# A change to a kernel

A Trainium2 kernel in raw Bass for eight cores. Each change is traced through the code before it is run; then its result is given, and at the end why.

## The inputs

The reference program's inputs, by name, type and shape, before any split over the cores:

~~~text
x: float32 [32, 128, 128]
ctx_1024: float32 [32, 77, 128]
g_xattn: float32 [2]
g_ffn: float32 [2]
L0_xattn_Wq: float32 [128, 128]
L0_xattn_Wkv: float32 [128, 256]
L0_xattn_Wo: float32 [128, 128]
L0_xattn_bo: float32 [128]
L0_ffn_W_enc: float32 [128, 256]
L0_ffn_b_enc: float32 [256]
L0_ffn_W_s2c: float32 [256, 64]
L0_ffn_b_s2c: float32 [64]
L0_ffn_Wr: float32 [64, 8]
L0_ffn_br: float32 [8]
L0_ffn_W1: float32 [8, 64, 128]
L0_ffn_b1: float32 [8, 128]
L0_ffn_W2: float32 [8, 128, 64]
L0_ffn_b2: float32 [8, 64]
L0_ffn_W_c2s: float32 [64, 256]
L0_ffn_b_c2s: float32 [256]
L0_ffn_W_dec: float32 [256, 128]
L0_ffn_b_dec: float32 [128]
L0_ffn_ln_g: float32 [128]
L0_ffn_ln_b: float32 [128]
L1_xattn_Wq: float32 [128, 128]
L1_xattn_bq: float32 [128]
L1_xattn_Wk: float32 [128, 128]
L1_xattn_bk: float32 [128]
L1_xattn_Wv: float32 [128, 128]
L1_xattn_bv: float32 [128]
L1_ffn_Wg: float32 [8, 128]
L1_ffn_routing_bias: float32 [8]
L1_ffn_W1: float32 [8, 341, 128]
L1_ffn_W2: float32 [8, 341, 128]
L1_ffn_W3: float32 [8, 128, 341]
L1_ffn_Ws1: float32 [341, 128]
L1_ffn_Ws2: float32 [341, 128]
L1_ffn_Ws3: float32 [128, 341]
~~~

## The kernel

This version passes the check below. Parts that the changes do not touch are left out, as marked.

~~~python
from contextlib import ExitStack
import numpy as np
import concourse.bass as bass
from concourse import mybir
CORES = 8
BATCHES, T, S, D = 32, 128, 77, 128
B = BATCHES // CORES
NB = 2
G = B // NB
GT = NB * T
AT, AS = B * T, B * S
HEADS = 16
HD = D // HEADS
NQ = 4
QUADS = HEADS // NQ
QR = NQ * HD
# ... lines 17 to 46 left out
RING = 8
PARTS = 4
W3_ORDER = (PARTS - 1, *range(PARTS - 1))
SMALL = [("ws", at[0], at[1], to) for at, to in (
    ((0, 512), 0), ((512, 1024), 512), ((WS["c2s"][0], NS_COLS), WK["c2s"][0]))]
PIECES = SMALL + [(w, i * W1C // PARTS, (i + 1) * W1C // PARTS, i * W1C // PARTS) for w, order in (
    ("w1", range(PARTS)), ("w2", range(PARTS)), ("w3", W3_ORDER)) for i in order]
PIECE = max(b - a for _, a, b, _ in PIECES)
class Signal:
    def __init__(self, sem, per):
        self.sem, self.per = sem, per
    def upto(self, g, k=None):
        return g * self.per + (self.per if k is None else k)
class Norm:
    def __init__(self, signal, sb, name, groups, n, tile, *stages):
        self.n, self.tile = n, tile
# ... lines 63 to 69 stand in the diff
    def mean(self, g, t):
        return self.mv[:, g * self.n + t, 0:1]
    def inverse(self, g, t):
        return self.work[:, 2, g * self.n + t:g * self.n + t + 1]
    def vector_stat(self, nc, g, t):
        nc.vector.bn_stats(self.stats[:, g * self.n + t, :], self.tile(g, t)).then_inc(self.steps.sem, 1)
    def vector_moment(self, nc, dve, g, t):
        dve.wait_ge(self.steps.sem, self.steps.upto(g, t + 1))
        nc.vector.bn_aggr(self.mv[:, g * self.n + t, :], self.stats[:, g * self.n + t, :]).then_inc(self.steps.sem, 1)
    def vector_moments(self, nc, dve, g):
        for t in range(self.n):
            self.vector_stat(nc, g, t)
        for t in range(self.n):
            self.vector_moment(nc, dve, g, t)
    def pool_inverse(self, nc, pool, g, exponent):
        v, y = (self.work[:, k, g * self.n:(g + 1) * self.n] for k in (0, 2))
        pool.wait_ge(self.steps.sem, self.steps.upto(g, 2 * self.n))
        nc.gpsimd.tensor_scalar(v, self.mv[:, g * self.n:(g + 1) * self.n, 1], 1.0, EPS, ALU.mult, ALU.add)\
# ... lines 88 to 93 stand in the diff
            nc.vector.tensor_scalar(out[:, t, :], self.tile(g, t), self.mean(g, t), self.inverse(g, t),
                                    ALU.subtract, ALU.mult).then_inc(self.rows.sem, 1)
    def tensor_turn(self, nc, pe, g, bank, rows, ident):
        for t in range(self.n):
            pe.wait_ge(self.rows.sem, self.rows.upto(g, t + 1))
            last = nc.tensor.transpose(bank[:, t * D:(t + 1) * D], rows[:, t, :], ident)
        last.then_inc(self.turned.sem, 1)
    def scalar_full(self, nc, act, g, bank, out):
        act.wait_ge(self.turned.sem, self.turned.upto(g))
        nc.scalar.copy(out, bank[:, 0:self.n * T]).then_inc(self.full.sem, 1)
    def scalar_high(self, nc, act, g, bank, high):
        act.wait_ge(self.turned.sem, self.turned.upto(g))
        nc.scalar.copy(high, bank[:, 0:self.n * T]).then_inc(self.high.sem, 1)
    def vector_low(self, nc, dve, g, bank, high, low):
        dve.wait_ge(self.high.sem, self.high.upto(g))
        nc.vector.tensor_tensor(low, bank[:, 0:self.n * T], high.bitcast(F32), ALU.subtract).then_inc(self.low.sem, 1)
# ... lines 110 to 112 left out
def unfold_step(nc, dve, unfold, made, g, step, t, v):
# ... lines 114 to 118 left out
    if step == "halve":
        last = nc.vector.tensor_scalar(v, t, -0.5, 0.5, ALU.mult, ALU.add)
# ... lines 121 to 124 left out
    else:
        last = nc.vector.tensor_tensor(t, t, t, ALU.mult)
    last.then_inc(unfold.sem, 1)
class Router:
    def __init__(self, signal, sb, name, k, tri, ident, extra, by_tanh):
# ... lines 130 to 143 left out
        self.steps = signal(f"{name}_steps", 9)
# ... lines 145 to 148 left out
        self.turned = signal(f"{name}_turned", 1)
# ... lines 150 to 152 left out
    def vector_logits(self, nc, dve, g, bank, bias):
        if g:
            dve.wait_ge(self.steps.sem, self.steps.upto(g - 1))
            dve.wait_ge(self.ranks.sem, self.ranks.upto(g - 1))
        nc.vector.tensor_tensor(self.lg[:, :, :], bank[:, 0:NB * E0].rearrange("p (t e) -> p t e", e=E0),
                                bias.rearrange("p (o e) -> p o e", o=1).to_broadcast([T, NB, E0]), ALU.add)\
            .then_inc(self.logits.sem, 1)
    def vector_shift(self, nc, dve, g):
        own = self.lg.rearrange("p t (e o) -> p t e o", o=1).to_broadcast([T, NB, E0, E0])
        other = self.lg.rearrange("p t (o e) -> p t o e", o=1).to_broadcast([T, NB, E0, E0])
        dve.wait_ge(self.logits.sem, self.logits.upto(g))
        nc.vector.tensor_reduce(self.top[:, :], self.lg[:, :, :], AX.X, ALU.max).then_inc(self.steps.sem, 1)
        nc.vector.tensor_tensor(self.eq[:, :, :, :], other, own, ALU.is_equal).then_inc(self.compared.sem, 1)
        nc.vector.tensor_tensor(self.gr[:, :, :, :], other, own, ALU.is_gt).then_inc(self.compared.sem, 1)
        dve.wait_ge(self.steps.sem, self.steps.upto(g, 1))
        nc.vector.tensor_tensor(self.d[:, :, :], self.lg[:, :, :], self.wide(self.top), ALU.subtract)\
            .then_inc(self.steps.sem, 1)
    def scalar_exp(self, nc, act, g):
        act.wait_ge(self.steps.sem, self.steps.upto(g, 2))
        if self.by_tanh:
            nc.scalar.activation(self.ex[:, :, :], self.d[:, :, :], ACT.Tanh, scale=TANH_SCALE).then_inc(self.exp.sem, 1)
# ... lines 174 to 178 left out
    def vector_step(self, nc, dve, g, i):
        if i in UNFOLD_STEPS:
            unfold_step(nc, dve, self.unfold, self.exp, g, i, self.ex[:, :, :], self.d[:, :, :])
        elif i == 0:
# ... lines 183 to 185 left out
            nc.vector.tensor_tensor(eq, eq, tri, ALU.mult).then_inc(self.ranks.sem, 1)
# ... lines 187 to 190 left out
        elif i == 2:
            dve.wait_ge(self.ranks.sem, self.ranks.upto(g))
            nc.vector.tensor_reduce(self.rank[:, :, :], self.gr[:, :, :, :], AX.X, ALU.add).then_inc(self.steps.sem, 1)
        elif i == 3:
            dve.wait_ge(self.steps.sem, self.steps.upto(g, 3))
# ... lines 196 to 199 left out
            nc.vector.scalar_tensor_tensor(out=self.em[:, :, :], in0=self.rank[:, :, :], scalar=self.k - 0.5,
                                           in1=self.ex[:, :, :], op0=ALU.is_lt, op1=ALU.mult).then_inc(self.steps.sem, 1)
        elif i == 4:
            dve.wait_ge(self.steps.sem, self.steps.upto(g, 4))
            nc.vector.tensor_reduce(self.tot[:, :], self.em[:, :, :], AX.X, ALU.add).then_inc(self.steps.sem, 1)
        elif i == 5:
            dve.wait_ge(self.steps.sem, self.steps.upto(g, 5))
            nc.vector.reciprocal(self.tot[:, :], self.tot[:, :]).then_inc(self.steps.sem, 1)
        elif i == 6:
            dve.wait_ge(self.steps.sem, self.steps.upto(g, 6))
            if g:
                dve.wait_ge(self.turned.sem, self.turned.upto(g - 1))
            nc.vector.tensor_tensor(self.d[:, :, :], self.em[:, :, :], self.wide(self.tot), ALU.mult)\
                .then_inc(self.steps.sem, 1)
            nc.vector.tensor_tensor(self.parts[:, :, 0:E0].bitcast(F32R), self.em[:, :, :], self.wide(self.tot), ALU.mult)\
                .then_inc(self.steps.sem, 1)
        else:
            n = self.n
            dve.wait_ge(self.steps.sem, self.steps.upto(g, 8))
            nc.vector.tensor_tensor(self.parts[:, :, n:n + E0].bitcast(F32R), self.d[:, :, :], self.parts[:, :, 0:E0],
                                    ALU.subtract).then_inc(self.steps.sem, 1)
    def tensor_turn(self, nc, pe, g, bank):
        pe.wait_ge(self.steps.sem, self.steps.upto(g))
        for t in range(NB):
            last = nc.tensor.transpose(bank[:, t * T:(t + 1) * T], self.parts[:, t, :], self.ident)
        last.then_inc(self.turned.sem, 1)
    def scalar_keep(self, nc, act, g, bank, out):
        act.wait_ge(self.turned.sem, self.turned.upto(g))
# ... lines 228 to 237 left out
def build(nc, x_d, ctxt_d, gates_d, wa_d, rows_d, const_d, ws_d, wf_d, wl_d, sel0_d, sel1_d, w1_d, w2_d, w3_d, out_d):
    with ExitStack() as ctx:
        def sb(name, shape, dt=F32):
            return ctx.enter_context(nc.sbuf_tensor(name, shape, dt))
        def signal(name, per=1):
            return Signal(ctx.enter_context(nc.semaphore(name)), per)
# ... lines 244 to 264 left out
        def wcol(name, i=0, n=None, rows=128):
            a, b = WF[name]
            return wf[0:rows, a:b] if n is None else wf[0:rows, a + i * n:a + (i + 1) * n]
# ... lines 268 to 282 left out
        zeroed = signal("zeroed")
        exponent_set = signal("exponent_set")
        sel0_zeroed, parts_zeroed, sel1_zeroed, rows_zeroed = (
            signal("sel0_zeroed"), signal("parts_zeroed", 2), signal("sel1_zeroed"), signal("rows_zeroed", 2))
        idle_ready = signal("idle_ready")
        half_b = sb("half_b", [128, 4])
        gl = sb("gl", [128, 2, D])
        f_xn = sb("f_xn", [T, G, NB, D])
        f_xt = sb("f_xt", [D, G, GT])
        te, tm = sb("te", [128, 2, GT]), sb("tm", [128, 2, GT])
        half_w = sb("half_w", [128, 2 * 2 * M0 + 2 * D])
        ones = sb("ones", [128, 128])
        idle = sb("idle", [128, 512], BF16)
        c_bias, dec_row = sb("c_bias", [128, 1]), sb("dec_row", [128, D])
        c32 = sb("c32", [128, GT])
        cs = sb("cs", [128, G, GT], F32R)
# ... lines 299 to 305 stand in the diff
        halves, gl_ready = signal("halves", 2), signal("gl_ready")
        bias_made, bias_ready = signal("bias_made"), signal("bias_ready", 2)
        enc_made, enc_tanh = signal("enc_made"), signal("enc_tanh", 2)
        c_made, c_full, c_high, c_ready, l_made = (signal(n) for n in ("c_made", "c_full", "c_high", "c_ready", "l_made"))
        z_made, g_made, r_ready, hp_ready, y_made = (
            signal(n, E0) for n in ("z_made", "g_made", "r_ready", "hp_ready", "y_made"))
        ys_high, ys_ready, m_made, d_made = (signal(n) for n in ("ys_high", "ys_ready", "m_made", "d_made"))
        m_tanh, dn_ready, f_bias, f_done = signal("m_tanh", 2), signal("dn_ready", NB), signal("f_bias"), signal("f_done", NB)
        bqs, bvt = sb("bqs", [128, 1]), sb("bvt", [128, D])
        kt, v1 = sb("kt", [D, AS]), sb("v1", [S, AT])
# ... lines 316 to 322 stand in the diff
        small_ready = signal("small_ready", 4)
        k1_made, k1_ready, v1_made, v1_ready = (signal(n) for n in ("k1_made", "k1_ready", "v1_made", "v1_ready"))
        q1_made, q1_ready, s_made, s_top, ss1_ready, ex1_ready, ex1_tanh = (
            signal(n) for n in ("q1_made", "q1_ready", "s_made", "s_top", "ss1_ready", "ex1_ready", "ex1_tanh"))
        ex1_halved, ex1_inverse, ex1_unfold = (signal(n) for n in ("ex1_halved", "ex1_inverse", "ex1_unfold"))
        tot_steps, p_turned, pt_ready, o_made, a_bias = (
            signal("tot_steps", 3), signal("p_turned"), signal("pt_ready"), signal("o_made"), signal("a_bias"))
        a_done, l1_made = signal("a_done", NB), signal("l1_made")
        h1_made, h2_made, gate_made, si_ready, ab_ready, ag_ready, ah_ready, al_ready, down_made = (
            signal(n, CH) for n in ("h1_made", "h2_made", "gate_made", "si_ready", "ab_ready", "ag_ready", "ah_ready",
                                    "al_ready", "down_made"))
        al_last = signal("al_last")
        od_ready, od_turned, x_out, stored = signal("od_ready"), signal("od_turned"), signal("x_out"), signal("stored", 16)
        a0_norm = Norm(signal, sb, "a0_norm", 1, B, lambda g, t: x[:, t, :], "rows")
        x_turned, xt_ready = signal("x_turned"), signal("xt_ready")
        k_made, kcs, kf_ready, kb_ready = signal("k_made", 2), signal("kcs", 2), signal("kf_ready"), signal("kb_ready", NQ - 1)
# ... lines 339 to 366 left out
        with ExitStack() as l1:
# ... lines 368 to 372 left out
            a_xn, b_xn = sb1("a_xn", [T, NB, D]), sb1("b_xn", [T, NB, D])
# ... lines 374 to 417 left out
        with nc.Block() as block:
            @block.sync
            def _(sp_):
# ... lines 421 to 440 left out
                for g in range(G):
# ... lines 442 to 444 left out
                sp_.wait_ge(stored.sem, 16 * G)
            @block.gpsimd
            def _(pool):
# ... lines 448 to 457 left out
                def ffn_bias(g):
                    pool.wait_ge(gl_ready.sem, 1)
                    pool.wait_ge(f_norm.rows.sem, f_norm.rows.upto(g))
                    nc.gpsimd.tensor_tensor(xh_of(g), xh_of(g), gl[:, 1:2, :].to_broadcast([T, NB, D]), ALU.add)\
                        .then_inc(f_bias.sem, 1)
                def attention_bias(g):
                    pool.wait_ge(small_ready.sem, 4)
                    pool.wait_ge(a_norm.rows.sem, a_norm.rows.upto(g))
# ... lines 466 to 480 left out
                nc.gpsimd.memset(sel0[:, :].bitcast(F32), 0.0).then_inc(sel0_zeroed.sem, 1)
                nc.gpsimd.memset(router0.parts[:, :, :], 0.0).then_inc(parts_zeroed.sem, 1)
                nc.gpsimd.memset(router1.parts[:, :, :], 0.0).then_inc(parts_zeroed.sem, 1)
                pool.wait_ge(sel0_zeroed.sem, 1)
                nc.gpsimd.dma_start(sel0[0:2 * E0, :], sel0_d.bitcast(F32R)).then_inc(sel0_in.sem, 16)
                pool.wait_ge(zeroed.sem, 3)
                nc.gpsimd.memset(vx[:, :, :, HD:HD + 1], 1.0).then_inc(zeroed.sem, 1)
                pool.wait_ge(exponent_set.sem, 1)
                a0_norm.pool_inverse(nc, pool, 0, exponent)
                pool.wait_ge(zeroed.sem, 4)
                pool.wait_ge(v_part.sem, 2)
                nc.gpsimd.tensor_tensor(vx_parts[:, :, :, 2, 0:HD], vr1.rearrange(heads, b=B, h=HEADS),
                                        vx_parts[:, :, :, 1, 0:HD], ALU.subtract).then_inc(v_third.sem, 1)
                pool.wait_ge(v_third.sem, 1)
                for u in range(UNITS):
# ... lines 496 to 504 stand in the diff
                        nc.gpsimd.memset(sel1[:, :].bitcast(F32), 0.0).then_inc(sel1_zeroed.sem, 1)
                ffn_bias(0)
                after_attention0(pool)
                pool.wait_ge(sel1_zeroed.sem, 1)
                nc.gpsimd.dma_start(sel1[0:2 * (E1 + 1), :], sel1_d.bitcast(F32R)).then_inc(sel1_in.sem, 16)
                piece_low_(small)
                ffn_bias(1)
                for i in range(small + 1, small + 3):
                    piece_low_(i)
# ... lines 514 to 519 stand in the diff
                b_norm.pool_inverse(nc, pool, 0, exponent)
                d_norm.pool_inverse(nc, pool, 1, exponent)
                for i in range(after_w2 - 2, after_w2 + 2):
                    piece_low_(i)
                for n in range(G * CH - LAST):
# ... lines 525 to 530 stand in the diff
                        piece_low_(after_w2 + 2)
                    if n == 8:
                        piece_low_(after_w2 + 3)
                    if n == 5:
                        attention_bias(1)
            @block.scalar
            def _(act):
                def exps(u):
                    act.wait_ge(t_full.sem, u + 1)
                    if u >= 2:
                        act.wait_ge(p2_ready.sem, u - 1)
                    nc.scalar.activation(p32[:, u % 2, :], bank_t[u % 2][0:S, :], ACT.Exp)
                    if u >= 4:
                        act.wait_ge(pv_done.sem, u - 3)
                    nc.scalar.activation(p1[:, u % 4, :], bank_t[u % 2][0:S, :], ACT.Exp).then_inc(p1_ready.sem, 1)
                def turned(b):
                    act.wait_ge(on_turned.sem, b + 1)
                    nc.scalar.copy(ot[:, b % 2, :], bank_w[:, 0:T]).then_inc(ot_ready.sem, 1)
# ... lines 549 to 554 stand in the diff
                    act.wait_ge(enc_made.sem, g + 1)
                    if g == 0:
                        act.wait_ge(halves.sem, 2)
                    if g:
                        act.wait_ge(c_made.sem, g)
                    for i in range(2):
                        nc.scalar.activation(te[:, i, :], bank_f[g][:, i * GT:(i + 1) * GT], ACT.Tanh,
                                             bias=half_b[:, i:i + 1], scale=0.5).then_inc(enc_tanh.sem, 1)
                def front_input(g):
                    act.wait_ge(c_made.sem, g + 1)
                    if g == 0:
                        act.wait_ge(bias_ready.sem, 2)
                    if g:
                        act.wait_ge(l_made.sem, g)
                        act.wait_ge(c_ready.sem, g)
                    nc.scalar.activation(c32[:, :], bank_f[g][:, 0:GT], ACT.Identity, bias=c_bias[:, :])\
                        .then_inc(c_full.sem, 1)
                    nc.scalar.activation(cs[:, g, :], bank_f[g][:, 0:GT], ACT.Identity, bias=c_bias[:, :])\
# ... lines 573 to 575 left out
                def relu(n):
# ... lines 577 to 579 left out
                    nc.scalar.activation(r[:, n % 2, :], bank_z[n % 2][:, 0:GT], ACT.Relu, bias=wcol("b1", n % E0, 1))\
# ... lines 581 to 586 left out
                def tail_tanh(g):
# ... lines 588 to 590 left out
                    for i in range(2):
                        nc.scalar.activation(tm[:, i, :], bank_c[:, i * GT:(i + 1) * GT], ACT.Tanh,
                                             bias=half_b[:, 2 + i:3 + i], scale=0.5).then_inc(m_tanh.sem, 1)
                def a_turned_rows(g):
                    if g:
                        act.wait_ge(q1_made.sem, g)
                    a_norm.scalar_full(nc, act, g, bank_p, a_xt[:, :])
                def a_queries(g):
# ... lines 599 to 603 left out
                    nc.scalar.activation(qt[:, :], bank_p[:, 0:GT], ACT.Identity, bias=bqs[:, :], scale=D ** -0.5)\
                        .then_inc(q1_ready.sem, 1)
                def a_exps(g):
# ... lines 607 to 610 left out
                    if g:
                        nc.scalar.activation(ex1[:, :, :], ss1[:, :, :], ACT.Tanh, scale=TANH_SCALE)\
# ... lines 613 to 649 left out
                for j in range(NQ - 1):
                    nc.scalar.activation(kb[:, j, :, :], kf.rearrange("d (b s) -> d b s", b=B), ACT.Copy,
                                         scale=cc("mask")[:, j:j + 1]).then_inc(kb_ready.sem, 1)
# ... lines 653 to 656 left out
                act.wait_ge(v_rest.sem, 1)
                nc.scalar.copy(vx_parts[:, :, :, 1, 0:HD], vr1.rearrange(heads, b=B, h=HEADS)).then_inc(v_part.sem, 1)
                for u in range(UNITS):
                    exps(u)
                    if u == 0:
                        queries_turned(1)
                    if u == 2:
                        act.wait_ge(small_in.sem, 32)
                        nc.scalar.activation(tg[:, :], g_raw[:, :], ACT.Tanh).then_inc(gate_tanh.sem, 1)
                        act.wait_ge(wf_in.sem, 16)
                        nc.scalar.mul(half_w[:, :], wf[:, WF["s2c"][0]:WF["dec"][1]], 0.5).then_inc(halves.sem, 1)
                        nc.scalar.mul(half_b[:, :], wf[:, WF["b_enc"][0]:WF["b_c2s"][1]], 0.5).then_inc(halves.sem, 1)
                    if u in (2 * QUADS - 1, 3 * QUADS - 1):
                        turned(u // QUADS - 1)
                    if u == 6:
                        act.wait_ge(bias_made.sem, 1)
# ... lines 673 to 678 stand in the diff
                piece_high_(0)
                front_input(0)
                piece_high_(1)
                turned(B - 1)
                act.wait_ge(k1_made.sem, 1)
                nc.scalar.activation(kt[:, :], bank_s[0][:, 0:AS], ACT.Identity, bias=lcol("bk")).then_inc(k1_ready.sem, 1)
                piece_high_(2)
                nc.scalar.mul(gl.rearrange("p a d -> p (a d)"), wf[:, WF["ln_g"][0]:WF["ln_b"][1]], tg[:, 2:3])\
                    .then_inc(gl_ready.sem, 1)
                act.wait_ge(v1_made.sem, 1)
                nc.scalar.copy(v1[:, :], bank_s[1][0:S, :]).then_inc(v1_ready.sem, 1)
                router0.scalar_exp(nc, act, 0)
                piece_high_(small)
# ... lines 692 to 697 stand in the diff
                for e in range(2, E0):
                    relu(e)
                    if e == 4:
                        front_input(1)
                    if e in (3, 6):
                        piece_high_(small + e // 3)
                tail_high(0)
                router0.scalar_exp(nc, act, 1)
                piece_high_(small + 3)
                tail_tanh(0)
                relu(E0)
                front_keep(1)
# ... lines 710 to 715 stand in the diff
                a_queries(0)
                tail_high(1)
                a_exps(0)
                a_turned(0)
                tail_tanh(1)
                for i in range(small + 6, after_w2 + 2):
                    piece_high_(i)
                nc.scalar.activation(table[:, :], tg[:, 0:1], ACT.Silu)
                b_high(0)
                router1.scalar_exp(nc, act, 0)
                for n in range(G * CH):
                    silu(n)
                    if n == 9:
                        a_exps(1)
                    if n == 21:
                        router1.scalar_exp(nc, act, 1)
                    if n >= 2:
                        chunk_high(n - 2)
                    if n == 2:
                        piece_high_(after_w2 + 2)
                    if n == 5:
# ... lines 737 to 742 stand in the diff
                        a_queries(1)
                    if n == 11:
                        a_turned(1)
                    if n == 18:
                        b_high(1)
                    if n == CH:
                        b_keep(1)
                    if n == CH + DOWN_LAG:
                        output(0)
                chunk_high(G * CH - 2)
                chunk_high(G * CH - 1)
                output(1)
            @block.vector
            def _(dve):
                def rotate(made, n, table, out, of, batches, done):
                    dve.wait_ge(made.sem, n)
                    out = out.rearrange("d (b t) -> d b t", b=batches)
                    nc.vector.tensor_tensor(
                        out, of.rearrange("d (b t) -> d b t", b=batches),
                        cc(table).rearrange("d (o t) -> d o t", o=1).to_broadcast(list(out.shape)), ALU.mult)\
# ... lines 763 to 768 left out
                def shift(u):
# ... lines 770 to 777 left out
                    parts = bank_o[b % 2][:, 0:HEADS * VP].rearrange("t (h n c) -> t h c n", h=HEADS, n=3)
                    nc.vector.tensor_reduce(sums(), parts, AX.X, ALU.add).then_inc(o_sum.sem, 1)
                def output_inverse(b):
                    dve.wait_ge(o_sum.sem, b + 1)
                    nc.vector.reciprocal(rec[:, b % 2, :], sums()[:, :, HD]).then_inc(o_rec.sem, 1)
                def output_divide(b):
                    dve.wait_ge(o_rec.sem, b + 1)
                    if b >= 2:
                        dve.wait_ge(on_turned.sem, b - 1)
                    nc.vector.tensor_tensor(on[:, b % 2, :, :], sums()[:, :, 0:HD],
                                            rec[:, b % 2, :].rearrange("t (h o) -> t h o", o=1)
                                            .to_broadcast([T, HEADS, HD]), ALU.mult).then_inc(on_ready.sem, 1)
                def residual0(b):
                    dve.wait_ge(w_done.sem, b + 1)
                    nc.vector.scalar_tensor_tensor(out=x[:, b, :], in0=bank_w[:, T:T + D], scalar=tg[:, 0:1],
                                                   in1=x[:, b, :], op0=ALU.mult, op1=ALU.add).then_inc(x_done.sem, 1)
# ... lines 794 to 801 stand in the diff
                    low = cs[M0:128, g, :]
                    nc.vector.tensor_tensor(low, c32[M0:128, :], low.bitcast(F32), ALU.subtract).then_inc(c_ready.sem, 1)
                def front_logits(g):
                    dve.wait_ge(l_made.sem, g + 1)
                    router0.vector_logits(nc, dve, g, bank_f[g], wcol("br"))
                    router0.vector_shift(nc, dve, g)
                def gated0(n):
                    dve.wait_ge(r_ready.sem, n + 1)
                    dve.wait_ge(g_made.sem, n + 1)
                    if n >= 3:
                        dve.wait_ge(y_made.sem, n - 2)
                    nc.vector.tensor_tensor(hp[:, n % 3, :], bank_g[n % 2][:, 0:GT], r[:, n % 2, :], ALU.mult)\
                        .then_inc(hp_ready.sem, 1)
                def tail_low(g):
                    dve.wait_ge(ys_high.sem, g + 1)
                    nc.vector.tensor_tensor(ys[M0:128, :], bank_y[M0:128, 0:GT], ys[M0:128, :].bitcast(F32), ALU.subtract)\
                        .then_inc(ys_ready.sem, 1)
                def tail_centre(g, t):
                    dve.wait_ge(gl_ready.sem, 1)
                    if g:
                        dve.wait_ge(f_done.sem, f_done.upto(g - 1))
                    dve.wait_ge(d_norm.steps.sem, d_norm.steps.upto(g, NB + t + 1))
                    nc.vector.scalar_tensor_tensor(out=dn[:, t, :], in0=bank_dec[g][:, t * D:(t + 1) * D],
                                                   scalar=d_norm.mean(g, t), in1=gl[:, 0, :], op0=ALU.subtract,
                                                   op1=ALU.mult).then_inc(dn_ready.sem, 1)
                def tail_add(g):
                    dve.wait_ge(d_norm.steps.sem, d_norm.steps.upto(g))
                    dve.wait_ge(dn_ready.sem, dn_ready.upto(g))
                    dve.wait_ge(f_bias.sem, g + 1)
                    for t in range(NB):
                        nc.vector.scalar_tensor_tensor(out=x[:, g * NB + t, :], in0=dn[:, t, :],
                                                       scalar=d_norm.inverse(g, t), in1=x[:, g * NB + t, :],
                                                       op0=ALU.mult, op1=ALU.add).then_inc(f_done.sem, 1)
# ... lines 835 to 844 stand in the diff
                    nc.vector.tensor_reduce(top[:, :], scores, AX.X, ALU.max).then_inc(s_top.sem, 1)
                    dve.wait_ge(s_top.sem, g + 1)
                    if g:
                        dve.wait_ge(ex1_ready.sem, g)
                    nc.vector.tensor_tensor(ss1[:, :, :], scores,
                                            top.rearrange("t (b o) -> t b o", o=1).to_broadcast([T, NB, S]),
                                            ALU.subtract).then_inc(ss1_ready.sem, 1)
                def a_halve():
                    dve.wait_ge(ex1_tanh.sem, 1)
                    nc.vector.tensor_scalar(ss1[:, :, :], ex1[:, :, :], -0.5, 0.5, ALU.mult, ALU.add)\
                        .then_inc(ex1_halved.sem, 1)
                def a_invert(t):
                    dve.wait_ge(ex1_halved.sem, 1)
                    nc.vector.reciprocal(ss1[:, t, :], ss1[:, t, :]).then_inc(ex1_inverse.sem, 1)
                def a_unfold():
                    dve.wait_ge(ex1_inverse.sem, NB)
                    nc.vector.tensor_scalar(ex1[:, :, :], ss1[:, :, :], -1.0, None, ALU.add).then_inc(ex1_unfold.sem, 1)
                    for k in range(2):
                        dve.wait_ge(ex1_unfold.sem, k + 1)
                        nc.vector.tensor_tensor(ex1[:, :, :], ex1[:, :, :], ex1[:, :, :], ALU.mult)\
                            .then_inc(ex1_unfold.sem, 1)
                def a_totals(g):
# ... lines 867 to 876 left out
                    nc.vector.tensor_scalar(tot[:, :], tot[:, :], tg[:, 1:2], None, ALU.mult).then_inc(tot_steps.sem, 1)
                def a_residual(g):
# ... lines 879 to 881 left out
                    for t in range(NB):
                        nc.vector.scalar_tensor_tensor(out=x[:, g * NB + t, :], in0=bank_p[:, t * D:(t + 1) * D],
                                                       scalar=tot[:, t:t + 1], in1=x[:, g * NB + t, :], op0=ALU.mult,
# ... lines 885 to 888 left out
                def b_rows(g):
                    if g:
                        dve.wait_ge(b_norm.turned.sem, g)
                    b_norm.vector_rows(nc, dve, g, b_xn[:, :, :])
# ... lines 893 to 898 left out
                def product(n):
# ... lines 900 to 906 left out
                    nc.vector.tensor_tensor(out, bank_h2[n % 2][:, 0:GT], si[:, n % 2, :], ALU.mult)\
                        .then_inc(ab_ready.sem, 1)
                def gated1(n):
# ... lines 910 to 915 left out
                    nc.vector.tensor_tensor(ag[:, n % 3, :], bank_gate[:, 0:GT], ab[:, n % 3, :], ALU.mult)\
                        .then_inc(ag_ready.sem, 1)
                def add_output(g):
                    dve.wait_ge(od_turned.sem, g + 1)
                    nc.vector.scalar_tensor_tensor(out=xh_of(g), in0=bank_p[:, 0:GT].rearrange("t (b d) -> t b d", b=NB),
                                                   scalar=tg[:, 3:4], in1=xh_of(g), op0=ALU.mult, op1=ALU.add)\
                        .then_inc(x_out.sem, 1)
                def rows0(t):
                    nc.vector.tensor_scalar(xn[:, t, :], x[:, t, :], a0_norm.mean(0, t), a0_norm.inverse(0, t),
                                            ALU.subtract, ALU.mult).then_inc(a0_norm.rows.sem, 1)
# ... lines 926 to 928 left out
                def quad_queries(c, g):
                    rows = slice(c * QR, (c + 1) * QR)
                    dve.wait_ge(qcs.sem, 2 * g + 2)
                    nc.vector.tensor_tensor(half(qz[rows, c, :], g), bank_q[g][1][rows, 0:GT], half(qc[rows, :], g), ALU.add)\
# ... lines 933 to 940 left out
                dve.wait_ge(a0_norm.steps.sem, a0_norm.steps.upto(0))
# ... lines 942 to 949 left out
                nc.vector.tensor_scalar(kb[:, NQ - 1, :, :], kf.rearrange("d (b s) -> d b s", b=B),
                                        cc("mask")[:, NQ - 1:NQ], None, ALU.mult).then_inc(kb_last.sem, 1)
# ... lines 952 to 955 left out
                for u in range(UNITS):
                    maximum(u)
                    shift(u)
# ... lines 959 to 973 left out
                        output(u // QUADS - 2)
                    if u in (2 * QUADS + 2, 3 * QUADS + 2):
                        if u // QUADS == 2:
                            dve.wait_ge(gate_tanh.sem, 1)
                        residual0(u // QUADS - 2)
                        if u // QUADS == 3:
                            front_norm(0)
                    if u == 2 * QUADS + 1:
                        dve.wait_ge(wl_in.sem, 16)
                        dve.wait_ge(parts_zeroed.sem, 2)
                        nc.vector.memset(router1.parts[:, :, E1:E1 + 1], 1.0).then_inc(small_ready.sem, 1)
                        nc.vector.memset(router1.parts[:, :, 2 * E1 + 1:2 * E1 + 2], 0.0).then_inc(small_ready.sem, 1)
                        nc.vector.tensor_scalar(bqs[:, :], lcol("bq"), D ** -0.5, None, ALU.mult)\
                            .then_inc(small_ready.sem, 1)
                        dve.wait_ge(gate_tanh.sem, 1)
# ... lines 989 to 995 stand in the diff
                front_logits(0)
# ... lines 997 to 1003 stand in the diff
                    if e == 5:
                        front_input_low(1)
                tail_low(0)
                front_logits(1)
                router0.vector_gates(nc, dve, 1)
                dve.wait_ge(d_made.sem, 1)
                d_norm.vector_moments(nc, dve, 0)
                for t in range(NB):
                    tail_centre(0, t)
                for e in range(E0):
# ... lines 1014 to 1021 stand in the diff
                a_totals(0)
                a_residual(0)
                b_norm_(0)
                dve.wait_ge(d_made.sem, G)
                d_norm.vector_moments(nc, dve, 1)
                b_rows(0)
                for t in range(NB):
                    tail_centre(1, t)
                b_low(0)
                b_logits(0)
                router1.vector_step(nc, dve, 0, router1.plan[0])
                for n in range(G * CH):
                    if 2 <= n < G * CH - 1:
                        gated1(n - 2)
                    if n == 10:
                        a_invert(1)
                    router_steps = router1.plan[slice(*ROUTER_STEPS.get(n, (0, 0)))]
                    for k in router_steps[:1]:
                        router1.vector_step(nc, dve, 1, k)
                    product(n)
                    if n == G * CH - 2:
                        gated1(n - 1)
                    if n == 0:
                        for k in router1.plan[1:6]:
                            router1.vector_step(nc, dve, 0, k)
                        tail_add(1)
                    if n == 1:
                        dve.wait_ge(f_done.sem, f_done.upto(1))
                        for t in range(NB):
                            a_norm.vector_stat(nc, 1, t)
                            router1.vector_step(nc, dve, 0, router1.plan[6 + t])
                        for t in range(NB):
                            a_norm.vector_moment(nc, dve, 1, t)
# ... lines 1055 to 1062 stand in the diff
                        a_halve()
                        a_invert(0)
                    if n == 10:
                        a_unfold()
                    if n == 11:
                        a_totals(1)
                    if n == 12:
                        a_residual(1)
                    if n == 13:
                        b_norm_(1)
                    if n == 17:
                        b_rows(1)
                    if n == 19:
                        b_low(1)
                    if n == 20:
                        b_logits(1)
# ... lines 1079 to 1082 left out
                for n in range(G * CH - LAST, G * CH):
# ... lines 1084 to 1088 left out
            def _(pe):
# ... lines 1090 to 1139 left out
                def front_turn(g):
                    f_norm.tensor_turn(nc, pe, g, bank_f[g], f_xn[:, g, :, :], ident)
                def front_encode(g):
                    pe.wait_ge(f_norm.full.sem, g + 1)
# ... lines 1144 to 1232 left out
                def tail_decode_rows(g):
                    if g == 0:
                        pe.wait_ge(router0.ready.sem, 1)
                    else:
                        pe.wait_ge(hp_ready.sem, G * E0)
# ... lines 1238 to 1248 left out
                def a_turn(g):
# ... lines 1250 to 1253 left out
                    a_norm.tensor_turn(nc, pe, g, bank_p, a_xn, ident)
                def a_queries(g):
                    pe.wait_ge(a_norm.full.sem, g + 1)
# ... lines 1257 to 1267 left out
                def a_turn_weights(g):
# ... lines 1269 to 1272 left out
                    if g == 0:
                        pe.wait_ge(router0.ready.sem, G)
# ... lines 1275 to 1288 left out
                def b_logits(g):
                    pe.wait_ge(b_norm.full.sem, g + 1)
# ... lines 1291 to 1299 left out
                def up(n):
# ... lines 1301 to 1303 left out
                    if n == 0:
                        pe.wait_ge(piece_low.sem, after_w2)
                        pe.wait_ge(r_ready.sem, G * E0)
                        pe.wait_ge(hp_ready.sem, G * E0)
                    if n == 1:
                        pe.wait_ge(dn_ready.sem, dn_ready.upto(G - 1))
# ... lines 1310 to 1313 left out
                    if n >= 2:
                        if n < G * CH - 1:
# ... lines 1316 to 1319 left out
                def spread_gate1(n):
# ... lines 1321 to 1323 left out
                    if c == 0:
                        if g == 0:
                            pe.wait_ge(sel1_in.sem, 16)
                            pe.wait_ge(ys_ready.sem, G)
# ... lines 1328 to 1340 left out
                def last_down(chunks):
                    out = bank_d[G - 1][:, 0:GT]
# ... lines 1343 to 1347 left out
                    for n in chunks:
                        if n >= G * CH - LAST:
                            pe.wait_ge(al_last.sem, n + 1 - (G * CH - LAST))
                        else:
                            pe.wait_ge(al_ready.sem, n + 1)
                        nc.tensor.matmul(out, w_of(w3h, w3l, ORDER[n])[0], al[:, n % 4, :], start=False,
                                         stop=n == G * CH - 1).then_inc(down_made.sem, 1)
                def turn_output(g):
                    pe.wait_ge(od_ready.sem, g + 1)
                    pe.wait_ge(router1.logits.sem, G)
# ... lines 1358 to 1370 left out
                def turn_queries(g):
                    if g:
                        pe.wait_ge(v_rest.sem, 1)
                    for t in range(NB):
                        pe.wait_ge(a0_norm.rows.sem, g * NB + t + 1)
# ... lines 1376 to 1478 left out
                for n in range(G * CH):
                    up(n)
                    if n == G * CH - 2:
# ... lines 1482 to 1506 left out
                down(G * CH - DOWN_LAG)
                last_down(range(G * CH - DOWN_LAG + 1, G * CH))
# ... lines 1509 to 1511 left out
def _constants():
# ... lines 1513 to 1522 left out
    scale = np.float32(HD ** -0.5)
    put("ident", np.eye(128, dtype=np.float32))
    put("cosq", cos * scale)
    put("sinq", sin * scale)
# ... lines 1527 to 1538 left out
def _pack(at, total, parts, rows=128):
    out = np.zeros((rows, total), np.float32)
# ... lines 1541 to 1545 left out
def _weights(i):
# ... lines 1547 to 1550 left out
    rows = lambda v: np.broadcast_to(v.reshape(1, -1), (128, v.size))
# ... lines 1552 to 1556 left out
    wf = _pack(WF, NF_COLS, {
# ... lines 1558 to 1561 left out
        "b_c2s": i["L0_ffn_b_c2s"].reshape(2, 128).T, "br": rows(i["L0_ffn_br"]),
        "ln_g": rows(i["L0_ffn_ln_g"]), "ln_b": rows(i["L0_ffn_ln_b"])})
    wl = _pack(WL, NL_COLS, {
        "q": i["L1_xattn_Wq"].T, "k": i["L1_xattn_Wk"].T, "v": i["L1_xattn_Wv"].T,
        "bq": i["L1_xattn_bq"].reshape(128, 1), "bk": i["L1_xattn_bk"].reshape(128, 1), "bv": rows(i["L1_xattn_bv"]),
        "wg": i["L1_ffn_Wg"].T, "rb": rows(i["L1_ffn_routing_bias"])})
# ... lines 1568 to 1573 left out
    return {
        "gates": np.broadcast_to(np.concatenate([i["g_xattn"], i["g_ffn"]]).reshape(1, 4), (128, 4)),
        "wa": np.concatenate([wq, wq[:, swap], wk, wk[:, swap], wv, i["L0_xattn_Wo"]], 1),
        "rows": np.concatenate([i["L0_xattn_bo"], i["L0_ffn_b_dec"]]).reshape(1, 2 * D), "const": const, "ws": ws,
        "wf": wf, "wl": wl, "sel0": sel0, "sel1": sel1, "w1": w1, "w2": w2,
        "w3": w3.reshape(CH, 128, D).transpose(1, 0, 2).reshape(128, W1C)}
def kernel(**inputs):
# ... lines 1581 to 1585 left out
    for core in range(CORES):
        own = slice(core * B, (core + 1) * B)
        in_maps.append({"in_x": np.ascontiguousarray(i["x"][own]),
                        "in_ctxt": np.ascontiguousarray(i["ctx_1024"][own].reshape(AS, D).T), **weights})
# ... lines 1590 to 1595 left out
~~~

## The check

Each version is built for the chip and then run in the instruction-level simulator with its race detector on. The run must end, and the outputs must be finite and agree with the reference within bounds. A version can fail by a data race, a semaphore race, a deadlock, NaN or inf, wrong values, a read of memory that it has not written, or a refusal by the build. The simulator fills memory that was never written with NaN and refuses most reads of bytes that still belong to an earlier tile. The race detector takes semaphore waits and drains, with what follows from them, as order. Queue order serves between TensorE's matmuls and transposes, except in the row-tile case below; on another engine it does not order a compute instruction's write after an earlier compute instruction's read, whatever the distance. It also counts as data races, when nothing orders them, two engines on one PSUM bank and 32-partition quadrant, reads included; two matmuls from different row tiles of one tiling mode into one bank and quadrant; and two Pool instructions in which different Q7 cores both read or both write the same 16 partitions, the cores being counted from each operand's start partition. A wait on an engine's compute instruction covers its earlier compute instructions. Most reads of SBUF or PSUM bytes last written under another tensor's name are refused, padding included.

## Change 1, to the kernel above

~~~diff
--- before.py
+++ after.py
@@ -63,7 +63,8 @@
         self.stats = sb(f"{name}_stats", [128, groups * n, 6])
         self.mv = sb(f"{name}_mv", [128, groups * n, 2])
         self.work = sb(f"{name}_work", [128, 3, groups * n])
-        self.steps = signal(f"{name}_steps", 2 * n + 2)
+        self.by_scalar = "shift" in stages
+        self.steps = signal(f"{name}_steps", 2 * n + (3 if self.by_scalar else 2))
         self.rows, self.turned, self.full, self.high, self.low = (
             signal(f"{name}_{stage}", n if stage == "rows" else 1) if stage in stages else None
             for stage in ("rows", "turned", "full", "high", "low"))
@@ -88,6 +89,17 @@
             .then_inc(self.steps.sem, 1)
         pool.wait_ge(self.steps.sem, self.steps.upto(g, 2 * self.n + 1))
         nc.gpsimd.tensor_tensor(y, v, exponent[:, 0:self.n], ALU.pow).then_inc(self.steps.sem, 1)
+    def pool_shift(self, nc, pool, g):
+        own = slice(g * self.n, (g + 1) * self.n)
+        pool.wait_ge(self.steps.sem, self.steps.upto(g, 2 * self.n + 2))
+        nc.gpsimd.scalar_tensor_tensor(out=self.work[:, 1, own], in0=self.mv[:, own, 0], scalar=-1.0,
+                                       in1=self.work[:, 2, own], op0=ALU.mult, op1=ALU.mult).then_inc(self.steps.sem, 1)
+    def scalar_rows(self, nc, act, g, out):
+        act.wait_ge(self.steps.sem, self.steps.upto(g))
+        for t in range(self.n):
+            nc.scalar.activation(out[:, t, :], self.tile(g, t), ACT.Identity,
+                                 bias=self.work[:, 1, g * self.n + t:g * self.n + t + 1], scale=self.inverse(g, t))\
+                .then_inc(self.rows.sem, 1)
     def vector_rows(self, nc, dve, g, out):
         dve.wait_ge(self.steps.sem, self.steps.upto(g))
         for t in range(self.n):
@@ -299,7 +311,8 @@
         gt0 = sb("gt0", [128, G, GT], F32R)
         ys = sb("ys", [128, GT], F32R)
         dn = sb("dn", [T, NB, D])
-        f_norm = Norm(signal, sb, "f_norm", G, NB, lambda g, t: x[:, g * NB + t, :], "rows", "turned", "full")
+        f_norm = Norm(signal, sb, "f_norm", G, NB, lambda g, t: x[:, g * NB + t, :], "rows", "turned", "full",
+                      "shift")
         bank_dec = [banks[7], banks[3]]
         d_norm = Norm(signal, sb, "d_norm", G, NB, lambda g, t: bank_dec[g][:, t * D:(t + 1) * D])
         router0 = Router(signal, sb, "router0", K0, cc("tri"), ident, 0, False)
@@ -316,7 +329,8 @@
         top, tot = sb("top", [T, NB]), sb("tot", [T, NB])
         xh1, xl1 = sb("xh1", [D, G, GT], F32R), sb("xl1", [D, G, GT], F32R)
         gt1 = sb("gt1", [128, G, GT], F32R)
-        a_norm = Norm(signal, sb, "a_norm", G, NB, lambda g, t: x[:, g * NB + t, :], "rows", "turned", "full")
+        a_norm = Norm(signal, sb, "a_norm", G, NB, lambda g, t: x[:, g * NB + t, :], "rows", "turned", "full",
+                      "shift")
         b_norm = Norm(signal, sb, "b_norm", G, NB, lambda g, t: x[:, g * NB + t, :], "rows", "turned", "full", "high",
                       "low")
         router1 = Router(signal, sb, "router1", K1, cc("tri"), ident, 1, True)
@@ -496,9 +510,11 @@
                     second_part(u)
                     if u == UNITS - 4:
                         f_norm.pool_inverse(nc, pool, 0, exponent)
+                        f_norm.pool_shift(nc, pool, 0)
                 for i in range(small):
                     if i == small - 1:
                         f_norm.pool_inverse(nc, pool, 1, exponent)
+                        f_norm.pool_shift(nc, pool, 1)
                     piece_low_(i)
                     if i == 1:
                         pool.wait_ge(pv_done.sem, UNITS)
@@ -514,6 +530,7 @@
                 d_norm.pool_inverse(nc, pool, 0, exponent)
                 piece_low_(small + 3)
                 a_norm.pool_inverse(nc, pool, 0, exponent)
+                a_norm.pool_shift(nc, pool, 0)
                 for i in range(small + 4, after_w2 - 2):
                     piece_low_(i)
                 attention_bias(0)
@@ -525,6 +542,7 @@
                     chunk_low(n)
                     if n == 1:
                         a_norm.pool_inverse(nc, pool, 1, exponent)
+                        a_norm.pool_shift(nc, pool, 1)
                     if n == 11:
                         b_norm.pool_inverse(nc, pool, 1, exponent)
                     if n == 3:
@@ -549,6 +567,12 @@
                 def piece_high_(i):
                     act.wait_ge(piece_in[i % RING].sem, 16 * (i // RING + 1))
                     nc.scalar.copy(piece(high_of, i), came(i)).then_inc(piece_high.sem, 1)
+                def front_rows(g):
+                    f_norm.scalar_rows(nc, act, g, f_xn[:, g, :, :])
+                def a_rows(g):
+                    if g:
+                        act.wait_ge(a_norm.turned.sem, g)
+                    a_norm.scalar_rows(nc, act, g, a_xn[:, :, :])
                 def front_turned(g):
                     f_norm.scalar_full(nc, act, g, bank_f[g], f_xt[:, g, :])
                 def front_tanh(g):
@@ -673,6 +697,7 @@
                         nc.scalar.activation(c_bias[:, :], bank_m[:, 0:1], ACT.Identity, bias=wcol("b_s2c"))\
                             .then_inc(bias_ready.sem, 1)
                         nc.scalar.copy(dec_row[:, :], bank_m[:, 2:2 + D]).then_inc(bias_ready.sem, 1)
+                front_rows(0)
                 front_turned(0)
                 turned(B - 2)
                 front_tanh(0)
@@ -692,6 +717,7 @@
                 after_attention0(act)
                 relu(0)
                 front_keep(0)
+                front_rows(1)
                 front_turned(1)
                 relu(1)
                 front_tanh(1)
@@ -710,6 +736,8 @@
                 relu(E0 + 1)
                 for e in range(2, E0):
                     relu(E0 + e)
+                    if e == 5:
+                        a_rows(0)
                     if e % 3 == 0:
                         piece_high_(small + 3 + e // 3)
                 a_turned_rows(0)
@@ -737,6 +765,8 @@
                         piece_high_(after_w2 + 3)
                     if n == 3:
                         b_keep(0)
+                    if n == 5:
+                        a_rows(1)
                     if n == 6:
                         a_turned_rows(1)
                     if n == 7:
@@ -794,8 +824,6 @@
                 def front_norm(g):
                     dve.wait_ge(x_done.sem, NB * (g + 1))
                     f_norm.vector_moments(nc, dve, g)
-                def front_rows(g):
-                    f_norm.vector_rows(nc, dve, g, f_xn[:, g, :, :])
                 def front_input_low(g):
                     dve.wait_ge(c_full.sem, g + 1)
                     dve.wait_ge(c_high.sem, g + 1)
@@ -835,10 +863,6 @@
                 def a_norm_(g):
                     dve.wait_ge(f_done.sem, f_done.upto(g))
                     a_norm.vector_moments(nc, dve, g)
-                def a_rows(g):
-                    if g:
-                        dve.wait_ge(a_norm.turned.sem, g)
-                    a_norm.vector_rows(nc, dve, g, a_xn[:, :, :])
                 def a_shift(g):
                     scores = bank_p[:, 0:NB * S].rearrange("t (b s) -> t b s", b=NB)
                     dve.wait_ge(s_made.sem, g + 1)
@@ -989,7 +1013,6 @@
                         nc.vector.tensor_scalar(bvt[:, :], lcol("bv"), tg[:, 1:2], None, ALU.mult)\
                             .then_inc(small_ready.sem, 1)
                 output(B - 2)
-                front_rows(0)
                 residual0(B - 2)
                 output(B - 1)
                 front_input_low(0)
@@ -997,7 +1020,6 @@
                 residual0(B - 1)
                 front_norm(1)
                 router0.vector_gates(nc, dve, 0)
-                front_rows(1)
                 after_attention0(dve)
                 for e in range(E0):
                     gated0(e)
@@ -1014,8 +1036,6 @@
                     if e == 3:
                         tail_add(0)
                         a_norm_(0)
-                    if e == 6:
-                        a_rows(0)
                     gated0(E0 + e)
                 a_shift(0)
                 tail_low(1)
@@ -1055,8 +1075,6 @@
                             router1.vector_step(nc, dve, 0, router1.plan[8 + t])
                         for k in router1.plan[10:]:
                             router1.vector_step(nc, dve, 0, k)
-                    if n == 5:
-                        a_rows(1)
                     if n == 8:
                         a_shift(1)
                     if n == 9:
~~~

### Trace

1. The hunks in order.
- `Norm.__init__`: adds `by_scalar`; `steps` gets `per` 2n+3 when "shift" is among the stages, else 2n+2.
- New methods: `pool_shift` writes `work[:, 1, own]`. `scalar_rows` reads the tile, `work[:, 1]` and `work[:, 2]`, writes `out` and increments `rows`.
- `f_norm` and `a_norm` get "shift" (n = NB = 2, G = 2, so `per` goes from 6 to 7).
- Pool: four `pool_shift` calls, one after each `pool_inverse` of `f_norm` and `a_norm`.
- Scalar: `front_rows` and `a_rows` defined; called before `front_turned(0)`, before `front_turned(1)`, at e == 5 and at n == 5.
- Vector: both definitions and their four calls removed.

2. Count of `steps`. For g = 0 Vector adds 4 (two `bn_stats`, two `bn_aggr`), `pool_inverse` 2 and `pool_shift` 1: 7 = `per`. `pool_inverse` waits 4 and then `upto(g, 2n+1)` = 5; `pool_shift` waits `upto(0, 6)` = 6; `scalar_rows` waits 7. For g = 1 the Vector moments wait 8 and 9, Pool waits 11, 12 and 13, Scalar waits 14. `d_norm`, `b_norm` and `a0_norm` have no "shift" and keep 2n+2. The counts agree.

3. Could Vector's group 1 increments of `f_norm.steps` meet a group 0 wait? The deleted `front_rows(0)` made Vector wait for the whole of group 0. Vector now reaches `front_norm(1)` after `front_input_low(0)`, which has `dve.wait_ge(c_full.sem, g + 1)`. `c_full` comes from Scalar's `front_input(0)`, behind `front_rows(0)`, whose wait is `steps` ≥ 7. That wait follows Pool's shift, so the group 1 increments come after every group 0 wait. Closed by `c_full`.

4. The same for `a_norm`. Vector's group 1 stats run at n == 1 of the `for n in range(G * CH)` loop. Before that `a_shift(0)` waits `s_made` ≥ 1. The first scores need the queries, PE's `a_queries` waits `a_norm.full`, and Scalar's `a_turned_rows(0)` that gives it stands after `a_rows(0)`. The chain passes Scalar's wait for 7, so group 1 cannot add early.

5. Operands of `pool_shift`. `mv[:, own, 0]` was written by `bn_aggr` before `steps` reached 4, and Pool waited for that. `work[:, 2, own]` is written by the pow, whose increment makes 6, and the shift waits for 6. The Trainium skill's GPSIMD page says program order is no barrier between Q7 cores; the semaphore wait is there. All three operands start at partition 0, so the cores' shares coincide. Group columns are disjoint: 0:2 and 2:4. Slot 1 exists in `[128, 3, groups * n]`, and printed `pool_inverse` uses slots 0 and 2 only. All operands are fp32 SBUF, none PSUM.

6. Is `nc.gpsimd.scalar_tensor_tensor` legal on Pool? Printed Pool code uses `tensor_scalar` and `tensor_tensor`; the fused form is printed only on Vector. The Trainium skill does not say that Pool refuses or accepts it. The ops are mult and mult, with an immediate -1.0. This remains a residual build risk with no line against it.

7. Operands of `scalar_rows`. The ScalarE page of the Trainium skill gives `func(scale * in + bias)`, each of scale and bias an immediate or a per-partition [128,1] pointer. Here scale is `inverse`, a [128,1] slice of `work[:, 2]`, and bias a [128,1] slice of `work[:, 1]`; both are fp32 and complete once `steps` is 7 or 14. The result is inverse·x − mean·inverse, equal to the old (x − mean)·inverse up to rounding. Identity already runs on this queue.

8. Accesses of `x`. `bn_stats` of `f_norm` follows `x_done` ≥ 2(g+1), and of `a_norm` follows `f_done`. Scalar's wait on `steps` therefore covers the writes of `x`. Later writers: `ffn_bias(g)` waits `f_norm.rows.upto(g)`, `attention_bias(g)` waits `a_norm.rows.upto(g)`. Both now wait on the two Scalar increments per group. `tail_add` waits `f_bias`. `residual0(2)` and `residual0(3)` touch other slices than the group 0 rows. No unordered pair appears.

9. Outputs. `f_xn[:, g]` has its own bytes per group. `a_xn` is reused: Scalar waits `a_norm.turned` ≥ 1 before group 1, after PE's group 0 reads. PE waits `rows.upto(g, t + 1)` before each transpose. `a_xn` is an l1 tensor; Scalar's first write follows `after_attention0(act)`, whose body is left out, and at e = 5 a wait on Pool and Vector progress through `a_norm.steps`.

10. Can Scalar's in-order queue close a cycle at a_rows(0)? It stands behind `relu(E0 + 5)`. Vector formerly issued these rows at e == 6 after `gated0(E0 + 5)`, which waits `r_ready` E0+6, hence that same relu. PE's `a_turn(0)` was therefore already unable to precede the matmul that this relu needs. Pool needs `piece_low_(small + 3)` before this shift; `piece_high_(small + 3)` is issued before `tail_tanh(0)`. `a_norm_(0)` is at Vector e == 3, which needs only earlier relus. No cycle.

11. `a_rows(1)`, at n = 5, follows `silu(5)` and `chunk_high(3)`. Vector formerly did the rows after `product(5)` and `gated1(3)`, so the PE work behind both already came before the turn. Pool's shift is at n == 1 after `chunk_low(1)`; `chunk_high(1)` was issued at Scalar n = 3. Vector's moments are at n == 1. No cycle.

12. `front_rows(0)` stands behind `exps(15)`, which needs PE's transpose of unit 15. Vector formerly did these rows after `shift(15)` and `output(B - 2)`. Where PE puts `front_turn(0)` relative to that transpose is left out. Scalar stood at `front_turned(0)` here already, and Pool's inverse waits for Vector's `front_norm(0)`.

13. `front_rows(1)` stands behind `relu(0)` and `front_keep(0)`. Vector formerly issued the rows before `gated0(0)`, with no dependence on `relu(0)`. If PE's `front_turn(1)` preceded the first z matmul, Scalar would wait for z and PE for rows. The PE order is left out. Scalar's printed order, `relu(0)`, `front_keep(0)`, `front_turned(1)`, `relu(1)`, puts the turn after these in Scalar's consumption, but does not prove PE's order. On Pool, inverse(1) needs the pieces 0 and 1, both copied high earlier. Open, without a printed cycle.

14. Removed Vector waits: `steps` of groups 0 and 1, and `a_norm.turned`. Steps 3 and 4 replace those before group 1 stats; Vector no longer writes `f_xn` or `a_xn`, so the `turned` wait went to Scalar with the write. What `after_attention0(dve)` itself waits for is left out.

15. The weighing. Counts, data order and semaphore order close on printed lines. The riskiest new access is Scalar's read of the Pool-made shift and inverse, closed by `act.wait_ge(self.steps.sem, self.steps.upto(g))` with `per` 7. Two unproven risks remain: the Pool instruction being refused (step 6), then a PE order that closes a cycle at `front_rows(1)` (step 13). Neither has a deciding printed line, so the forecast is a pass.

Verdict before the run: it passes the check (chance of passing: 64 in 100).

### Result

The version was refused by the build.

~~~text
ValueError: I-155: Engine Pool is invalid for TensorScalarPtr instruction. Must be DVE. A scalar_tensor_tensor runs only on the Vector engine (DVE), and the compiler refuses the program. Use nc.vector.scalar_tensor_tensor
  line 1611, in kernel: build(nc, *args)
  line 460, in build: @block.gpsimd
  line 513, in _: f_norm.pool_shift(nc, pool, 0)
  line 95, in pool_shift: nc.gpsimd.scalar_tensor_tensor(out=self.work[:, 1, own], in0=self.mv[:, own, 0], scalar=-1.0,
~~~

## Trying a fix

Step 6 named this risk: `pool_shift` calls `nc.gpsimd.scalar_tensor_tensor`, which the build refuses on Pool as `TensorScalarPtr` (instruction I-155). All four calls share that method. The repair needs `tensor_scalar`, then `tensor_tensor`, with a counted wait between; staying on Pool keeps Vector free of the shift.

~~~diff
--- before.py
+++ after.py
@@ -65,5 +65,5 @@
         self.work = sb(f"{name}_work", [128, 3, groups * n])
         self.by_scalar = "shift" in stages
-        self.steps = signal(f"{name}_steps", 2 * n + (3 if self.by_scalar else 2))
+        self.steps = signal(f"{name}_steps", 2 * n + (4 if self.by_scalar else 2))
         self.rows, self.turned, self.full, self.high, self.low = (
             signal(f"{name}_{stage}", n if stage == "rows" else 1) if stage in stages else None
@@ -93,6 +93,9 @@
         own = slice(g * self.n, (g + 1) * self.n)
         pool.wait_ge(self.steps.sem, self.steps.upto(g, 2 * self.n + 2))
-        nc.gpsimd.scalar_tensor_tensor(out=self.work[:, 1, own], in0=self.mv[:, own, 0], scalar=-1.0,
-                                       in1=self.work[:, 2, own], op0=ALU.mult, op1=ALU.mult).then_inc(self.steps.sem, 1)
+        nc.gpsimd.tensor_scalar(self.work[:, 1, own], self.mv[:, own, 0], -1.0, 0.0, ALU.mult, ALU.add)\
+            .then_inc(self.steps.sem, 1)
+        pool.wait_ge(self.steps.sem, self.steps.upto(g, 2 * self.n + 3))
+        nc.gpsimd.tensor_tensor(self.work[:, 1, own], self.work[:, 1, own], self.work[:, 2, own], ALU.mult)\
+            .then_inc(self.steps.sem, 1)
     def scalar_rows(self, nc, act, g, out):
         act.wait_ge(self.steps.sem, self.steps.upto(g))
~~~

Both Pool forms already stand in `pool_inverse`. With n = 2 a group now counts 4 + 2 + 2 = 8, the new `per`; Pool waits 6 and 7, Scalar waits 8, and group 1 adds 8 more. The product is still minus mean times inverse. The refusal may have hidden a deadlock at `front_rows(1)`, where PE's order is left out, or a race in `a_xn`. Neither has a printed line for it, so a pass is more likely. Chance of passing: 72 in 100.

The patched version passed the check.

The pass confirms that the build takes the two Pool instructions and that the counts agree in the simulator; the patched version was not run on a chip. The patch cures the fault and keeps the rows on Scalar. It gives up the single fused instruction: each of the four `pool_shift` calls gains one Pool instruction and one wait. No run tested the raised `per` or the new wait alone. No other printed place needs mending.

## Why change 1 failed

The deciding rule comes from the build's message: a `scalar_tensor_tensor` runs only on the Vector engine, whatever its operands. Before the change every printed use stood on `nc.vector`, and `vector_rows`, a method that stays but that `f_norm` and `a_norm` no longer use, subtracted the mean and multiplied by the inverse in one Vector `tensor_scalar` per tile, so Pool needed no shift. The build stopped before any wait or count of the change was judged.

On a chip. The build refuses this version, so no program exists and nothing reaches a chip.

The trace in hindsight. Step 6 asked the right question and left "a residual build risk with no line against it". Step 15 named it first among the unproven risks, yet forecast a pass at 64, treating the missing support as neutral. The printed uses pointed the other way: before the change each printed `scalar_tensor_tensor`, such as those in `residual0`, `tail_add` and `add_output`, is on `nc.vector`, while the printed Pool arithmetic is `tensor_scalar` and `tensor_tensor`. That is evidence, not proof.

Steps 2 and 5 counted `steps` correctly for the failing text. Step 15's riskiest access, Scalar's read, is not where the version failed: the fault is an opcode on an engine. What proved false in step 15 is the forecast. Step 13's open question about a cycle is not borne out: the patched version keeps the calls in that order and its run ends.

To carry over. When a change adds a fused instruction to an engine on which the kernel never issues it, check the engine rule for that opcode before its semaphores, and do not count `scalar_tensor_tensor` as legal on Pool because `tensor_scalar` and `tensor_tensor` are.
